# A change to a kernel

A Trainium2 kernel in raw Bass. Each change is traced through the code before it is run; then its result is given, and at the end why.

## The inputs

The reference program's inputs, by name, type and shape:

~~~text
x: float32 [32, 128, 128]
cond_256: float32 [32, 32]
cond_64: float32 [32, 64]
L0_cond_input_basis: float32 [32, 128]
L0_cond_mode_to_rank: float32 [32, 64]
L0_cond_output_basis: float32 [64, 128]
L0_attn_W_q: float32 [128, 128]
L0_attn_W_k: float32 [128, 128]
L0_attn_W_v: float32 [128, 128]
L0_attn_W_o: float32 [128, 128]
L0_attn_gn_weight: float32 [128]
L0_attn_gn_bias: float32 [128]
L0_cond2_rms_w: float32 [128]
L0_cond2_wg_W: float32 [128, 8]
L0_cond2_wg_b: float32 [8]
L0_cond2_gg_W: float32 [32, 8]
L0_cond2_gg_b: float32 [8]
L0_cond2_W1: float32 [8, 128, 256]
L0_cond2_b1: float32 [8, 256]
L0_cond2_W2: float32 [8, 256, 256]
L0_cond2_b2: float32 [8, 256]
L0_cond2_W3: float32 [8, 256, 128]
L0_cond2_b3: float32 [8, 128]
L0_ffn_w_gate: float32 [8, 128]
L0_ffn_W1: float32 [8, 128, 512]
L0_ffn_b1: float32 [8, 512]
L0_ffn_W2: float32 [8, 512, 128]
L0_ffn_b2: float32 [8, 128]
L1_cond_Wqkv: float32 [384, 128]
L1_cond_bqkv: float32 [384]
L1_cond_Wout: float32 [128, 128]
L1_cond_bout: float32 [128]
L1_cond_Wc1: float32 [128, 160]
L1_cond_bc1: float32 [128]
L1_cond_Wc2: float32 [16, 128]
L1_cond_bc2: float32 [16]
L1_cond_We1: float32 [128, 32]
L1_cond_be1: float32 [128]
L1_cond_We2: float32 [128, 128]
L1_cond_be2: float32 [128]
L1_cond_ln_g: float32 [128]
L1_cond_ln_b: float32 [128]
L1_attn_Wq: float32 [128, 1024]
L1_attn_Wk: float32 [128, 1024]
L1_attn_Wv: float32 [128, 1024]
L1_attn_Wb: float32 [128, 8]
L1_attn_Wa: float32 [128, 8]
L1_attn_A_log: float32 [8]
L1_attn_dt_bias: float32 [8]
L1_attn_Wg: float32 [128, 1024]
L1_attn_o_norm_w: float32 [128]
L1_attn_Wo: float32 [1024, 128]
L1_attn_W_fc: float32 [128, 512]
L1_attn_W_proj: float32 [512, 128]
L1_cond2_q_right: float32 [4, 32]
L1_cond2_spectral_gate: float32 [1, 1, 1, 32]
L1_ffn_W_in: float32 [128, 512]
L1_ffn_b_in: float32 [512]
L1_ffn_W_out: float32 [512, 128]
L1_ffn_b_out: float32 [128]
~~~

## The kernel

This version passes the check below. Parts that the changes do not touch are left out, as marked.

~~~python
from contextlib import ExitStack
import concourse.bass as bass
import numpy as np
from concourse import mybir
B = 32
T = 128
D = 128
GB = 4
GROUPS = B // GB
GT = GB * T
NE = 8
HALVES = 2
# ... lines 13 to 20 left out
AX = mybir.AxisListType
class Chain:
    def __init__(self, eng, sem):
        self.eng, self.sem, self.base, self.n = eng, sem, 0, 0
    def turn(self, it, per_turn, before=0):
        self.base, self.n = it * per_turn + before, 0
    def link(self, ins):
        ins.then_inc(self.sem, 1)
        self.n += 1
        self.eng.wait_ge(self.sem, self.base + self.n)
class Memory:
# ... lines 32 to 37 left out
    def sb(self, name, shape, dt=F32):
        return self.ctx.enter_context(self.nc.sbuf_tensor(f"{self.stage}_{name}", shape, dt))
    def ps(self, name, shape, dt=F32):
        return self.ctx.enter_context(self.nc.psum_tensor(f"{self.stage}_{name}", shape, dt))
    def sem(self, name):
        self.sems.append(self.nc.alloc_semaphore(f"{self.stage}_{name}"))
        return self.sems[-1]
# ... lines 45 to 47 left out
SLOTS = 256
TILES = 2 * B * T // SLOTS + NE - 1
# ... lines 50 to 53 left out
def router(m):
# ... lines 55 to 64 left out
    for s in ("logits", "shifted", "exp", "picked", "counted", "placed", "rows_kept"):
        g[s] = m.sem("gate_" + s)
    g["scattered"] = [m.sem(f"scattered{i}") for i in range(PR)]
# ... lines 68 to 75 left out
def gate_shift(nc, ch, g):
    ch.link(nc.vector.tensor_reduce(g["mx"][:], g["lg"][:], AX.X, ALU.max))
    nc.vector.tensor_tensor(g["lg"][:], g["lg"][:], over_experts(g["mx"][:]),
                            ALU.subtract).then_inc(g["shifted"], 1)
# ... lines 80 to 82 left out
def gate_pick(nc, dve, ch, g, c, n):
# ... lines 84 to 86 left out
        last = nc.vector.max(g["t8"][:, b, :], c["e"][:, n * GB + b, :])
# ... lines 88 to 91 left out
        last = nc.vector.match_replace(g["rest"][:, b, :], g["t8"][:, b, :], c["e"][:, n * GB + b, :], 2.0)
    ch.link(last)
    nc.vector.tensor_scalar(g["kept"][:].rearrange("p e b -> p b e"), g["rest"][:, :, 0:NE], 1.5, None, ALU.is_ge).then_inc(g["picked"], 1)
def gate_count(nc, pe, g, w, n, out):
    pe.wait_ge(g["picked"], n + 1)
# ... lines 97 to 99 left out
    nc.tensor.matmul(out[:, 0:NE * GB], w["ones"][:], by_pair, start=True, stop=True)
    nc.tensor.matmul(out[:, NE * GB:2 * NE * GB], w["below"][:], by_pair, start=True, stop=True).then_inc(g["counted"], 1)
def gate_place(nc, dve, ch, g, c, n, counts):
# ... lines 103 to 108 left out
    dve.wait_ge(g["picked"], n + 1)
# ... lines 110 to 131 left out
def tile_tables(nc, ch, g, w, c):
    shape = [128, TILES, NE]
# ... lines 134 to 136 left out
    ch.link(nc.vector.tensor_tensor(g["over"][:], g["cnt"][:].unsqueeze(2).to_broadcast([128, NE, 16]),
                                    w["steps"][:].unsqueeze(1).to_broadcast([128, NE, 16]), ALU.is_gt))
# ... lines 139 to 141 left out
    ch.link(nc.vector.tensor_tensor(g["first"][:], g["ends"][:], g["tiles"][:], ALU.subtract))
# ... lines 143 to 162 left out
    ch.link(nc.vector.tensor_tensor(c["no_token"][:], w["spare"][:], c["no_token"][:], ALU.subtract))
def pair_weights(nc, ch, c, one, total):
    by_block = lambda ap: ap.rearrange("p e b -> p b e")
    ex = c["e"][:, :, 0:NE]
    ch.link(nc.vector.tensor_reduce(total[:], ex, AX.X, ALU.add))
    ch.link(nc.vector.reciprocal(total[:], total[:]))
    for k in range(2):
        ch.link(nc.vector.tensor_tensor(by_block(one[:]), by_block(c["pos"][:]), c["place"][:, k, :].unsqueeze(2).to_broadcast([128, B, NE]), ALU.is_equal))
        ch.link(nc.vector.tensor_tensor(by_block(one[:]), by_block(one[:]), ex, ALU.mult))
        ch.link(nc.vector.tensor_reduce(c["weight"][:, k, :], by_block(one[:]), AX.X, ALU.add))
    ch.link(nc.vector.tensor_tensor(c["weight"][:], c["weight"][:], total[:].unsqueeze(1).to_broadcast([128, 2, B]), ALU.mult))
def mixing_basis(nc, w, c, dram, start_loads):
# ... lines 175 to 282 stand in the diff
    EPS_GN, EPS_RMS = 1e-5, 1e-6
    with ExitStack() as ctx:
        m = Memory(nc, ctx, "ret")
        xT = c["x1T"]
        proj = m.sb("proj", [K, GT])
        hid = m.sb("hid", [R, GT])
# ... lines 289 to 291 left out
        vm = m.sb("vm", [128, 2, GB, HQ * (D + 8)])
# ... lines 293 to 296 left out
        spread = m.sb("spread", [128, GB])
        gmean = m.sb("gmean", [128, GB])
        scale = m.sb("scale", [128, GB])
# ... lines 300 to 307 left out
        g = router(m)
        s_ps = [m.ps(f"sp{i}", [128, HQ, T]) for i in range(HQ)]
        y_ps = [m.ps(f"yp{i}", [128, GT]) for i in range(2)]
# ... lines 311 to 317 stand in the diff
             "primed", "proj_made", "proj_kept", "hid_made", "hid_kept", "q_made", "q_kept", "k_made", "k_kept",
             "v_made", "v_kept", "qm_made", "s_made", "p_made", "raw_kept", "p3_made", "y_made", "means", "mean_made", "spreads",
             "var_made", "affine", "yn_kept", "o_made", "x1_kept", "sq_kept", "turned", "gn_var", "gn_root", "gate_seen", "late_seen", "rms_var", "rms_root",
             "chain", "pool_chain"))
        HD = HQ - 1
        def of_cond(ap, u):
            return ap[:, of_group(u)].unsqueeze(2)
        def own_heads(rows):
            return rows.rearrange("p (k x) -> p k x", k=HQ)[:, :, 0:D].rearrange("p k (q y) -> p k q y", q=HQ)[:, :, :, 0:8]
# ... lines 327 to 334 stand in the diff
                ch = Chain(pool, pool_chain)
                def mask(u, b):
                    pool.wait_ge(raw_kept, u * GB + b + 2)
# ... lines 338 to 340 left out
                def norm_root(n):
                    pool.wait_ge(gn_var, n + 1)
                    nc.gpsimd.tensor_tensor(scale[:], scale[:], minus_half[:], ALU.pow).then_inc(gn_root, 1)
# ... lines 344 to 349 stand in the diff
                    if u < GROUPS:
                        mask(u, 0)
                    if 0 <= r < GROUPS:
# ... lines 353 to 366 left out
            def _(pe):
                def project_1(v):
                    pe.wait_ge(x_in[v], 16)
# ... lines 370 to 373 left out
                    nc.tensor.matmul(xa[0:K, :], w["ibT"][:], xT[:, v, :], start=True, stop=True).then_inc(proj_made, 1)
                def project_2(v):
                    pe.wait_ge(proj_kept, v + 1)
                    nc.tensor.matmul(xa[0:R, :], c["mtr"][:], proj[:], start=True, stop=True).then_inc(hid_made, 1)
                def project_q(v):
                    pe.wait_ge(hid_kept, v + 1)
                    nc.tensor.matmul(xa[:], c["obw"][:, 0:D], hid[:], start=True, stop=True).then_inc(q_made, 1)
                def project_k(v, h):
                    if v >= 2:
                        pe.wait_ge(yn_kept, v - 1)
                    nc.tensor.matmul(y_ps[h][:], c["obw"][:, D:2 * D], hid[:], start=True, stop=True).then_inc(k_made, 1)
# ... lines 385 to 387 left out
                        last = nc.tensor.matmul(xa[:, b * T:(b + 1) * T], hid[:, b * T:(b + 1) * T], c["obw"][:, 2 * D:3 * D],
                                                start=True, stop=True)
                    last.then_inc(v_made, 1)
                def scores(u, half, b):
# ... lines 392 to 396 left out
                    for i in range(HQ):
                        rows = slice(i * 32, (i + 1) * 32)
# ... lines 399 to 416 left out
                def norm_var(n):
                    pe.wait_ge(spreads, n + 1)
                    nc.tensor.matmul(tb[:, 8:8 + GB], w["by8"][:], spread[:], start=True, stop=True).then_inc(var_made, 1)
# ... lines 420 to 425 left out
                        last = nc.tensor.transpose(tb[:, b * T:(b + 1) * T], xT[:, n, b * T:(b + 1) * T], w["ident"][:])
# ... lines 427 to 433 left out
                        last = nc.tensor.matmul(xa[:, b * NE:(b + 1) * NE], xT[:, m, b * T:(b + 1) * T], c["wg1"][:], start=True, stop=True)
# ... lines 435 to 483 left out
            def _(act):
# ... lines 485 to 494 left out
                def keep_raw(u, b):
                    act.wait_ge(s_made, u * GB * HQ + b * HQ + HQ)
                    nc.scalar.copy(pT[:, b % 2, HD * HQ:, :], s_ps[HD][:]).then_inc(raw_kept, 1)
                def norm(n, h):
                    act.wait_ge(affine, n + 1)
                    for b in range(GB):
                        last = nc.scalar.activation(yn[:, b * T:(b + 1) * T], y_ps[h][:, b * T:(b + 1) * T], ACT.Identity,
                                                    bias=shift[:, b:b + 1], scale=scale[:, b:b + 1])
                    last.then_inc(yn_kept, 1)
                def keep_rows(n):
# ... lines 505 to 515 left out
                    nc.scalar.copy(g["pairs"][:, n % PR, :, :, D], w["pair"][:, of_group(n), :]).then_inc(g["rows_kept"], 1)
                act.sem_inc(raw_kept, 1)
                act.wait_ge(primed, 2)
# ... lines 519 to 541 left out
            def _(dve):
                ch = Chain(dve, chain)
                def keep_proj(v):
                    dve.wait_ge(proj_made, v + 1)
                    nc.vector.tensor_tensor(proj[:].rearrange("p (b t) -> p b t", t=T), xa[0:K, :].rearrange("p (b t) -> p b t", t=T),
                                            of_cond(w["condTp"], v).to_broadcast([K, GB, T]), ALU.mult).then_inc(proj_kept, 1)
                def keep_hid(v):
                    dve.wait_ge(hid_made, v + 1)
                    nc.vector.tensor_tensor(hid[:].rearrange("p (b t) -> p b t", t=T), xa[0:R, :].rearrange("p (b t) -> p b t", t=T),
                                            of_cond(w["rankTp"], v).to_broadcast([R, GB, T]), ALU.mult).then_inc(hid_kept, 1)
# ... lines 552 to 577 left out
                def norm_spread(u):
# ... lines 579 to 582 left out
                    nc.vector.tensor_tensor(spread[:], dev[:], mv[:, :, 1], ALU.add).then_inc(spreads, 1)
                def norm_affine(u):
                    dve.wait_ge(var_made, u + 1)
                    nc.vector.tensor_scalar(scale[:], tb[:, 8:8 + GB], EPS_GN, None, ALU.add).then_inc(gn_var, 1)
# ... lines 587 to 591 left out
                def residual(n):
                    dve.wait_ge(o_made, n + 1)
                    nc.vector.tensor_tensor(xT[:, n, :], tb[:], xT[:, n, :], ALU.add).then_inc(x1_kept, 1)
# ... lines 595 to 605 left out
                def gate_norm(n):
                    dve.wait_ge(rms_root, n + 1)
                    dve.wait_ge(gate_seen, n + 1)
                    ch.link(nc.vector.tensor_tensor(g["lg"][:], seen[:, 0:GB * NE].rearrange("p (b e) -> p b e", e=NE), over_experts(rms[:]), ALU.mult))
# ... lines 610 to 617 stand in the diff
                keep_q(0)
                keep_k(0, 0)
                decay(0, 0)
                for u in range(GROUPS + 2):
# ... lines 622 to 674 left out
        nc.gpsimd.indirect_dma_start(results, bass.IndirectOffsetOnAxis(ap=aim[:, t % AR, j:j + 1], axis=0),
                                     y[:, t % YS, j, :], None).then_inc(stored[t % YS], 16)
# ... lines 677 to 679 left out
def tiles_first(nc, m, w, c, dram, E2, loaded_2):
# ... lines 681 to 687 left out
    xT = m.sb("xT", [128, 2, SLOTS])
# ... lines 689 to 695 left out
    gathered = [m.sem(f"gathered{i}") for i in range(XR)]
    stored = [m.sem(f"stored{i}") for i in range(YS)]
    aimed, chain = m.sem("aimed"), m.sem("chain")
    turned, x_kept, staged, h1_made, h1_kept, h2_made, h2_kept, y_made, y_kept = (
        m.sem(s) for s in ("turned", "x_kept", "staged", "h1_made", "h1_kept", "h2_made", "h2_kept", "y_made", "y_kept"))
# ... lines 701 to 714 left out
    def tensor(pe):
        def turn(t):
            pe.wait_ge(gathered[t % XR], 16 * (t // XR + 1))
            if t >= 2:
                pe.wait_ge(x_kept, t - 1)
            for j in range(2):
                last = nc.tensor.transpose(xT_ps[t % 2][:, j * 128:(j + 1) * 128], xg[:, t % XR, j, 0:D], w["ident"][:])
            last.then_inc(turned, 1)
        def first_layer(t):
# ... lines 724 to 727 left out
            for i in range(HT):
                nc.tensor.matmul(h1_ps[t % 2][:, i, :], W1(t, i), xT[:, t % 2, :], start=True, stop=True).then_inc(h1_made, 1)
# ... lines 730 to 755 left out
    def scalar(act):
        def first_layer(t):
            if t >= 2:
                act.wait_ge(h2_made, HT * (t - 1))
            for i in range(HT):
                act.wait_ge(h1_made, HT * (t + 1))
                nc.scalar.activation(h1[:, t % 2, i, :], h1_ps[t % 2][:, i, :], ACT.Relu, bias=b1(t, i)).then_inc(h1_kept, 1)
        def second_layer(t):
            if t >= 2:
                act.wait_ge(y_made, t - 1)
            for i in range(HT):
                act.wait_ge(h2_made, HT * (t + 1))
                nc.scalar.activation(h2[:, t % 2, i, :], h2_ps[t % 2][:, i, :], ACT.Relu, bias=b2(t, i)).then_inc(h2_kept, 1)
# ... lines 769 to 773 left out
    def vector(dve):
        ch = Chain(dve, chain)
        def stage_weights(t):
# ... lines 777 to 779 left out
            nc.vector.tensor_copy(wt[:, t % WR, :], w["E1"][:, bass.ds(e, 1), :].squeeze(1)).then_inc(staged, 1)
        def keep_x(t):
# ... lines 782 to 784 left out
            nc.vector.tensor_copy(xT[:, t % 2, :], xT_ps[t % 2][:, 0:SLOTS]).then_inc(x_kept, 1)
# ... lines 786 to 811 left out
def field_basis(nc, m, w, c, dram, banks):
# ... lines 813 to 827 left out
    first, r_kept, fp_made, var, root, normed, turned, turn_kept, logits, peak, exps, fa, stored, chain = (
        m.sem("f_" + s) for s in ("first", "r_kept", "fp_made", "var", "root", "normed", "turned", "turn_kept",
# ... lines 830 to 834 left out
    def tensor(pe):
        nc.tensor.matmul(c1_ps[:], w["Wc1cT"][:], w["condT"][:], start=True, stop=True)
        nc.tensor.matmul(r_ps[:], w["We1T"][:], w["condT"][:], start=True, stop=True).then_inc(first, 1)
        pe.wait_ge(r_kept, 1)
        nc.tensor.matmul(fp_ps[:], r[:], w["We2T"][:], start=True, stop=False)
        nc.tensor.matmul(fp_ps[:], w["ones"][0:1, 0:B], w["be2"][:], start=False, stop=True).then_inc(fp_made, 1)
        pe.wait_ge(normed, 1)
        nc.tensor.transpose(fpT_ps[:], fp[:], w["ident"][0:B, 0:B]).then_inc(turned, 1)
        pe.wait_ge(turn_kept, 1)
        nc.tensor.matmul(fa_ps[:], fpT[:], w["peT"][:], start=True, stop=True).then_inc(logits, 1)
    def scalar(act):
        nc.scalar.activation(c["expA"][:], w["Alog"][:], ACT.Exp)
        act.wait_ge(var, 1)
        nc.scalar.activation(rstd[:], rstd[:], ACT.Sqrt).then_inc(root, 1)
        act.wait_ge(peak, 1)
        nc.scalar.activation(e[:], fa_ps[:], ACT.Exp, bias=mx[:], accum_out=z[:]).then_inc(exps, 1)
    def vector(dve):
        ch = Chain(dve, chain)
# ... lines 853 to 886 left out
def combine_first(nc, m, w, c, dram, loaded_2, banks, stored, YS):
# ... lines 888 to 895 left out
    weighed, mixed, turned, m_kept, lg_kept, chain = (m.sem("mix_" + s) for s in ("weighed", "mixed", "turned", "m_kept", "lg_kept", "chain"))
# ... lines 897 to 908 left out
    def tensor(pe):
        def turn(u):
            pe.wait_ge(mixed, u + 1)
            if u >= 2:
                pe.wait_ge(m_kept, u - 1)
            for b in range(GB):
                last = nc.tensor.transpose(turn_ps[u % 2][:, b * T:(b + 1) * T], g["pairs"][:, u % PR, b, 0, 0:D], w["ident"][:])
            last.then_inc(turned, 1)
# ... lines 917 to 952 left out
        ch = Chain(dve, chain)
# ... lines 954 to 1003 left out
def tiles_second(nc, m, w, c, dram):
# ... lines 1005 to 1011 left out
    xT = m.sb("xT", [128, 2, SLOTS])
# ... lines 1013 to 1019 left out
    aimed, chain = m.sem("aimed"), m.sem("chain")
    turned, x_kept, staged, h_made, h_kept, y_made, y_kept = (
        m.sem(s) for s in ("turned", "x_kept", "staged", "h_made", "h_kept", "y_made", "y_kept"))
# ... lines 1023 to 1033 left out
    def tensor(pe):
        def turn(t):
            pe.wait_ge(gathered[t % XR], 16 * (t // XR + 1))
            if t >= 2:
                pe.wait_ge(x_kept, t - 1)
            for j in range(2):
                last = nc.tensor.transpose(xT_ps[t % 2][:, j * 128:(j + 1) * 128], xg[:, t % XR, j, 0:D], w["ident"][:])
            last.then_inc(turned, 1)
# ... lines 1042 to 1073 left out
        ch = Chain(dve, chain)
# ... lines 1075 to 1107 left out
def combine_second(nc, m, w, c, dram, turn_ps, stored, YS):
    YR = 3
    yt = m.sb("yt", [128, YR, GB, 2, D])
    rows = m.sb("rows", [128, 2, GB, D])
# ... lines 1112 to 1115 left out
    weighed, mixed, turned, x_kept, padded, primed = (m.sem("mix_" + s) for s in ("weighed", "mixed", "turned", "x_kept", "padded", "primed"))
# ... lines 1117 to 1137 left out
                last = nc.tensor.transpose(turn_ps[u % 2][:, b * T:(b + 1) * T], rows[:, u % 2, b, :], w["ident"][:])
# ... lines 1139 to 1148 left out
            nc.vector.tensor_tensor(x2T[:, u % 2, :], turn_ps[u % 2], c["x1T"][:, u, :], ALU.add).then_inc(x_kept, 1)
# ... lines 1150 to 1181 left out
def field_attention(nc, w, c, dram):
    NH, HQ, GH = 16, 4, 8
    SCALE = HEAD_DIM ** -0.5
    EPS = 1e-6
    with ExitStack() as ctx:
        m = Memory(nc, ctx, "field")
        xT = m.sb("xT", [128, 2, GT])
        qT = m.sb("qT", [128, 2, GT])
# ... lines 1190 to 1192 left out
        vm = m.sb("vm", [128, 2, GB, HQ * (D + 8)])
# ... lines 1194 to 1217 left out
        raw = m.sb("raw", [128, GB, 2 * GH])
# ... lines 1219 to 1229 left out
        x_in = [m.sem(f"x_in{i}") for i in range(2)]
# ... lines 1231 to 1239 left out
        with nc.Block() as block:
# ... lines 1241 to 1275 left out
            def _(pool):
# ... lines 1277 to 1307 left out
                def root(u):
# ... lines 1309 to 1311 left out
                    nc.gpsimd.tensor_tensor(dg[:], w["ident"][:].unsqueeze(1).to_broadcast([128, GB, T]),
                                            r[:].unsqueeze(2).to_broadcast([128, GB, T]), ALU.mult).then_inc(s["dg_made"], 1)
# ... lines 1314 to 1339 left out
            def _(pe):
# ... lines 1341 to 1360 left out
                def scores(n, half, b, pair, group):
# ... lines 1362 to 1366 left out
                    for i in (2 * pair, 2 * pair + 1):
                        rows = slice(i * 32, (i + 1) * 32)
                        nc.tensor.matmul(s_ps[i][:], qT[rows, half, b * T:(b + 1) * T], km[rows, half, :, b * T:(b + 1) * T],
                                         start=True, stop=True).then_inc(s["s_made"], 1)
                def turn(n, slot, i):
                    pe.wait_ge(s["exps"], n * HQ + i + 1 + EXPS0)
                    pe.wait_ge(s["pt_kept"], n * HQ + i - 1 + TURNED0)
                    for k in range(HQ):
                        last = nc.tensor.transpose(pt_ps[i % 2][:, k, :], p[:, slot, i * HQ + k, :], w["ident"][:])
                    last.then_inc(s["turned"], 1)
# ... lines 1377 to 1387 left out
                        last = nc.tensor.transpose(xa[:, b * T:(b + 1) * T], fe[:, h, b, :, :].rearrange("p h d -> p (h d)"), w["ident"][:])
# ... lines 1389 to 1402 left out
                    nc.tensor.matmul(xa[:], w["ones"][:], dg[:].rearrange("p b t -> p (b t)"), start=True, stop=True).then_inc(s["rt_made"], 1)
# ... lines 1404 to 1408 left out
                        last = nc.tensor.transpose(bank[0:GB * GH, at:at + T], al[:, g, :, :].rearrange("p b h -> p (b h)"), w["ident"][:])
# ... lines 1410 to 1544 left out
            def _(dve):
# ... lines 1546 to 1628 left out
                before = ch.n
                LINKS = 2
# ... lines 1631 to 1673 left out
def delta_rule(nc, w, dram, x3, late, start_late, late_in):
    H, HH = 8, 4
    BL, NB = 32, 4
    AHEAD = RING = 8
# ... lines 1678 to 1687 left out
    with ExitStack() as ctx:
# ... lines 1689 to 1711 left out
        prod = m.sb("prod", [128, BL * BL // 4])
# ... lines 1713 to 1729 left out
        n_ps = m.ps("np", [128, GT])
# ... lines 1731 to 1765 left out
        with nc.Block() as block:
# ... lines 1767 to 1887 left out
            def _(pe):
# ... lines 1889 to 1893 left out
                def project_kq(p, units):
                    for u in units:
# ... lines 1896 to 1900 left out
                        ps = x_ps[h // HH][:, h % HH, :]
# ... lines 1902 to 1970 left out
                        last = nc.tensor.transpose(w_ps[:, j, :], og[:, h, :], w["ident"][:])
# ... lines 1972 to 2008 left out
                def step(t, k):
                    r, q, p, before, g = Row(t, k), Row(t, k + AHEAD), Row(t, k + AHEAD + 1), Row(t, k - 1), group_of(t, k)
# ... lines 2011 to 2082 left out
            def _(act):
# ... lines 2084 to 2136 left out
                def step(t, k):
                    r, p, before, g = Row(t, k), Row(t, k + AHEAD + 1), Row(t, k - 1), group_of(t, k)
# ... lines 2139 to 2180 left out
            def _(pool):
                ch = Chain(pool, s["inverting"])
                def inverses(p, lanes=slice(0, 128), late=None):
# ... lines 2184 to 2191 left out
                    own = dd[lanes, :, :]
                    ch.link(nc.gpsimd.tensor_tensor(own, ll[lanes, :, :].rearrange("p j i -> p i j"), minus[lanes, :].unsqueeze(2).to_broadcast([n, BL, BL]), ALU.mult))
                    ch.link(nc.gpsimd.tensor_tensor(own.rearrange("p i j -> p (i j)")[:, 0:BL * BL:BL + 1], w["ones"][lanes, 0:BL], w["ones"][lanes, 0:BL], ALU.mult))
# ... lines 2195 to 2220 left out
                before = ch.n
# ... lines 2222 to 2234 left out
            def _(dve):
# ... lines 2236 to 2262 left out
                def solve(r, wave):
# ... lines 2264 to 2266 left out
                    for pair, g in pieces(wave):
                        rows, two, at = slice(g * BL, (g + 1) * BL), slice(2 * pair, 2 * pair + 2), slice(2 * pair % HH, 2 * pair % HH + 2)
# ... lines 2269 to 2343 left out
                def step(t, k):
                    r, q, before, g = Row(t, k), Row(t, k + AHEAD), Row(t, k - 1), group_of(t, k)
# ... lines 2346 to 2380 left out
                ch.link(nc.vector.tensor_copy(eye[:], w["ident"][:].unsqueeze(1).to_broadcast([128, H, T])))
                nc.vector.tensor_scalar(w["dWo"][:], w["dWo"][:], w["onw"][:], None, ALU.mult).then_inc(s["folded"], 1)
# ... lines 2383 to 2392 left out
                before = ch.n
# ... lines 2394 to 2396 left out
def last_layer(nc, w, dram, x3):
# ... lines 2398 to 2401 left out
    with ExitStack() as ctx:
# ... lines 2403 to 2424 left out
        out_stored = [m.sem(f"out_stored{i}") for i in range(2)]
# ... lines 2426 to 2428 left out
        s = {n: m.sem(n) for n in names}
        pieces = lambda g: 2 if g == 0 else 1
        before = lambda g: sum(pieces(i) for i in range(g))
        def parts(g, first):
            return [slice(first + i * 2 // pieces(g), first + (i + 1) * 2 // pieces(g)) for i in range(pieces(g))]
        with nc.Block() as block:
            @block.sync
            def _(sp):
                sp.dma_start(xp[:], dram["xpT"][GROUPS, :, :]).then_inc(s["x_in"], 16)
                sp.dma_start(xs[:], dram["x2T"][GROUPS, :, :]).then_inc(s["x_in"], 16)
# ... lines 2439 to 2444 left out
            def _(pe):
# ... lines 2446 to 2451 left out
                def spread(k):
                    pe.wait_ge(s["peak_made"], k + 1)
                    nc.tensor.matmul(s_ps[0:1, 0:128], peak[:], w["ident"][:], start=True, stop=True).then_inc(s["peak_turned"], 1)
                    pe.wait_ge(s["one_made"], k + 1)
                    nc.tensor.matmul(s_ps[:, 128:129], w["ones"][0:1, :], one[:], start=True, stop=True).then_inc(s["one_spread"], 1)
# ... lines 2457 to 2463 left out
                def output(g):
                    if g > 1:
                        pe.wait_ge(s["o_kept"], g - 1)
                    for i in range(pieces(g)):
                        for high in range(2):
                            pe.wait_ge(s["t_high" if high else "t_low"], before(g) + i + 1)
                            for j in range(*parts(g, 2 * high)[i].indices(HT)):
                                first, final = i == 0 and high == 0 and j == 0, j == HT - 1
# ... lines 2472 to 2475 left out
                pe.wait_ge(s["x_in"], 32)
# ... lines 2477 to 2496 left out
            def _(act):
                def keep_xr(g):
                    act.wait_ge(s["xr_made"], g + 1)
                    nc.scalar.copy(xr[:, g, :], turn_ps[g % 2][:]).then_inc(s["xr_kept"], 1)
# ... lines 2501 to 2505 left out
                def round_low(g):
                    for i, part in enumerate(parts(g, 0)):
                        act.wait_ge(s["t_low_made"], before(g) + i + 1)
                        nc.scalar.activation(f2[:, g % 3, part, :], f2[:, g % 3, part, :], ACT.Identity, bias=shift[:]).then_inc(s["t_low"], 1)
                keep_xr(0)
                act.wait_ge(s["x_in"], 32)
# ... lines 2512 to 2522 left out
                act.wait_ge(s["scaled"], 1)
# ... lines 2524 to 2528 left out
            def _(pool):
                def round_high(g):
                    for i, part in enumerate(parts(g, 2)):
                        pool.wait_ge(s["t_high_made"], before(g) + i + 1)
                        nc.gpsimd.tensor_tensor(f2[:, g % 3, part, :], f2[:, g % 3, part, :],
                                                shift[:].unsqueeze(2).to_broadcast([128, part.stop - part.start, GT]), ALU.add).then_inc(s["t_high"], 1)
                pool.wait_ge(s["x_in"], 32)
# ... lines 2536 to 2548 left out
            def _(dve):
                ch = Chain(dve, s["chain"])
                def peak_of_xr(g):
                    dve.wait_ge(s["xr_kept"], g + 1)
                    nc.vector.tensor_reduce(am[:, g:g + 1], xr[:, g, :], AX.X, ALU.max, apply_absolute_value=True).then_inc(s["am_made"], 1)
                def scale(k):
# ... lines 2555 to 2558 left out
                    nc.vector.tensor_reduce(one[:], s_ps[0:1, 0:128], AX.X, ALU.max).then_inc(s["one_made"], 1)
# ... lines 2560 to 2587 left out
                nc.vector.reciprocal(r2[:], r2[:]).then_inc(s["r2_made"], 1)
# ... lines 2589 to 2598 left out
                scale(0)
                ch.link(nc.vector.tensor_scalar(gsc[:], w["in_scale"][:], sc[:, 0:1], None, ALU.mult))
                nc.vector.reciprocal(gsc[:], gsc[:]).then_inc(s["scaled"], 1)
# ... lines 2602 to 2605 left out
                scale(1)
                ch.link(nc.vector.reciprocal(isc[:], sc[:, 1:2]))
# ... lines 2608 to 2610 left out
                round_hidden(2)
                for g in range(GROUPS):
                    output(g)
                    if g + 3 < GROUPS:
# ... lines 2615 to 2621 stand in the diff
           "pair": (128, B, 2), "steps": (128, 16),
           "region": (128, NE), "region_tile": (128, NE), "slot": (128, 2), "spare": (128, TILES, 2)}
EXPERTS_2 = {"E2": (128, NE, PACKED)}
ROUTED = {"e": ((128, B, 2 * NE), F32), "pos": ((128, NE, B), F32), "place": ((128, 2, B), F32), "weight": ((128, 2, B), F32),
          "owner": ((1, TILES), I32), "where": ((1, TILES), I32), "valid": ((128, TILES, 2), F32), "no_token": ((128, TILES, 2), F32),
          "x1T": ((128, GROUPS, GT), F32)}
FIELDS = {"Wc1cT": (32, 128), "Wc1xT": (128, 128), "We1T": (32, 128), "We2T": (128, 128), "be2": (1, 128), "be1": (128, 1),
          "bc1": (128, 1), "lng": (32, 128), "lnb": (32, 128), "peT": (128, 128), "Alog": (128, 8), "WqT1": (128, 128),
          "WkT1": (128, 128), "WvT1": (128, 128), "bq": (128, 1), "bk": (128, 1), "bvb": (128, 128), "bvc": (128, 1), "Wc2T": (128, 16),
          "bc2b": (128, 16), "WoutT": (128, 128), "bout": (128, 1), "eps6": (128, 1), "Wba": (128, 16), "dtb": (128, 8)}
DELTA = {"dWq": (128, 1024), "dWk": (128, 1024), "dWv": (128, 1024), "dWg": (128, 1024), "dWo": (128, 8, 128),
         "onw": (128, 1), "offblock": (128, 128), "headrow": (128, 2, 32), "headpick": (128, 8)}
LAST = {"Wfc": (128, 512), "Wproj": (128, 4, 128), "qleft_all": (128, 32), "qright": (128, 4), "qleft": (128, 4),
# ... lines 2635 to 2641 stand in the diff
    dram = {"xT": I["xT"], "outT": outT}
    for name, shape in (("x2T", (GROUPS + 3, 128, GT)), ("pairs", (NE * CAP, ROW)),
                        ("y1", (2 * B * T + TILES * SLOTS, D)), ("y2", (2 * B * T + TILES * SLOTS, D)), ("fa", (B, T)),
                        ("aT", (GROUPS + 2, 128, GT)), ("hT", (GROUPS + 2, 128, GT)), ("beta", (GROUPS + 2, T, 32)),
# ... lines 2646 to 2657 stand in the diff
        for k in names:
            for name in sets[k]:
                sp.dma_start(w[name][:], I[name]).then_inc(loaded[k], 16)
# ... lines 2661 to 2666 stand in the diff
            def _(sp):
                if not started:
                    start(sp, k)
                sp.wait_ge(loaded[k], 16 * len(sets[k]))
    with ExitStack() as layer1:
        place(layer1, SHARED)
        place(layer1, DELTA)
        with ExitStack() as field:
            for name, shape in KEPT.items():
                c[name] = field.enter_context(nc.sbuf_tensor(f"c_{name}", shape, F32))
            place(field, HEADS)
            place(field, FIELDS)
            with ExitStack() as layer0:
                place(layer0, EXPERTS)
                for name, (shape, dt) in ROUTED.items():
                    c[name] = layer0.enter_context(nc.sbuf_tensor(f"c_{name}", shape, dt))
                with ExitStack() as mixing:
# ... lines 2684 to 2691 stand in the diff
                experts_second(nc, w, c, dram)
            field_attention(nc, w, c, dram)
        arrived("delta")
        x3 = layer1.enter_context(nc.sbuf_tensor("w_x3", (128, GROUPS, GT), F32))
        late = layer1.enter_context(nc.sbuf_tensor("w_late", (128, sum(int(np.prod(shape[1:])) for shape in LAST.values())), F32))
        for name, shape in TURNED.items():
            w[name] = layer1.enter_context(nc.sbuf_tensor(f"w_{name}", shape, F32))
        at = 0
        for name, shape in LAST.items():
            size = int(np.prod(shape[1:]))
            w[name] = late[:, at:at + size] if len(shape) == 2 else late[:, at:at + size].rearrange("p (a b) -> p a b", b=shape[2])
# ... lines 2703 to 2705 left out
def laid_out(i):
    f = np.float32
    turned = lambda z: np.ascontiguousarray(z.T)
    column = lambda z: z[:, None]
    tiles = lambda z, n: z.reshape(n, 128, -1).transpose(1, 0, 2)
    rows = lambda z, n=128: np.broadcast_to(z[None], (n, z.shape[0]))
    behind = lambda z: np.concatenate([z, np.zeros((z.shape[0], GB), f)], 1)
    eye = np.eye(128, dtype=f)
    head, pos, block = np.arange(128) // 8, np.arange(T), np.arange(T) // 32
    a = {}
    xT = i["x"].reshape(GROUPS, GT, D).transpose(0, 2, 1)
# ... lines 2717 to 2722 stand in the diff
    a["wgb"], a["ggb"] = i["L0_cond2_wg_b"][None], i["L0_cond2_gg_b"][None]
    a["by8"] = ((head[:, None] == head[None]) / 8).astype(f)
    a["WoT"], a["gnw"], a["gnb"] = turned(i["L0_attn_W_o"]), column(i["L0_attn_gn_weight"]), column(i["L0_attn_gn_bias"])
    gamma = (1 - 2.0 ** (-5.0 - head))[:, None]
    a["grown"] = np.stack([gamma ** pos / np.sqrt(8.0), gamma ** -pos.astype(np.float64)], 1).astype(f)
    a["causal"] = (pos[None] >= pos[:, None]).astype(f)
    a["inquarter"] = (head[:, None] % 4 == np.arange(4)[None]).astype(f)
    a["condTp"], a["rankTp"] = behind(i["cond_256"].T), behind(i["cond_64"].T)
    across = lambda z: np.broadcast_to(z[None], (128,) + z.shape)
    a["E1"] = np.concatenate([i["L0_cond2_W1"].transpose(1, 0, 2), i["L0_cond2_W2"].reshape(NE, 2, 128, 256).transpose(2, 0, 1, 3).reshape(128, NE, 512),
                              i["L0_cond2_W3"].reshape(NE, 2, 128, D).transpose(2, 0, 1, 3).reshape(128, NE, 256)]
                             + [i["L0_cond2_" + k].reshape(NE, 2, 128).transpose(2, 0, 1) for k in ("b1", "b2")] + [across(i["L0_cond2_b3"])], 2)
    a["E2"] = np.concatenate([i["L0_ffn_W1"].transpose(1, 0, 2), i["L0_ffn_W2"].reshape(NE, 4, 128, D).transpose(2, 0, 1, 3).reshape(128, NE, 512),
                              i["L0_ffn_b1"].reshape(NE, 4, 128).transpose(2, 0, 1), across(i["L0_ffn_b2"])], 2)
    a["wg2"] = turned(i["L0_ffn_w_gate"])
    a["below"], a["count"] = (pos[:, None] < pos[None]).astype(f), rows(pos.astype(f))
# ... lines 2739 to 2748 left out
    inv = f(10000.0) ** np.repeat(np.arange(0, D, 2, dtype=f) / f(D), 2)
# ... lines 2750 to 2765 left out
    spread = lambda q: q[part].transpose(0, 2, 1).reshape(128, 4)
# ... lines 2767 to 2776 left out
def kernel(**inputs):
# ... lines 2778 to 2782 left out
    I = {k: nc.dram_tensor(f"in_{k}_dram", shape, F32, kind="ExternalInput").ap() for k, shape in INPUTS.items()}
# ... lines 2784 to 2787 left out
~~~

## The check

Each version is built for the chip and then run in the instruction-level simulator with its race detector on. The run must end, and the outputs must be finite and agree with the reference within bounds. A version can fail by a data race, a semaphore race, a deadlock, NaN or inf, wrong values, a read of memory that it has not written, or a refusal by the build. The simulator fills memory that was never written with NaN and refuses most reads of bytes that still belong to an earlier tile.

## Change 1, to the kernel above

~~~diff
--- before.py
+++ after.py
@@ -175,108 +175,100 @@
     K, R = 32, 64
     with ExitStack() as ctx:
         m = Memory(nc, ctx, "basis")
-        a = m.sb("a", [R + K, R])
-        cols = m.sb("cols", [R + K, R])
-        diag = m.sb("diag", [R, 2, R])
-        rp = m.sb("rp", [R + K, 1])
-        fac = m.sb("fac", [R + K, 1])
-        cross = m.sb("cross", [R + K, 1])
-        row1 = m.sb("row1", [R + K, R])
-        qs = m.sb("qs", [R + K, R])
-        q0 = m.sb("q0", [K, R])
-        prod = m.sb("prod", [K, R])
-        sgn = m.sb("sgn", [K, R])
+        rows = [m.sb("rows_low", [K, R + K]), m.sb("rows_high", [K, R])]
+        rawT = m.sb("rawT", [K, 2, K])
+        bc = m.sb("bc", [K, R + K])
+        over = [m.sb(f"over{i}", [K, K]) for i in range(2)]
+        own = m.sb("own", [K, 2, K])
+        inv = m.sb("inv", [K, 2])
+        root = m.sb("root", [K, 2])
+        fac = m.sb("fac", [K, 1])
+        scaled = m.sb("scaled", [K, R])
+        prod = m.sb("prod", [K, 2, K])
+        sgn = m.sb("sgn", [K, 2])
+        qT = m.sb("qT", [K, 2, K])
         gg = m.sb("gg", [K, B, NE])
         bias = m.sb("bias", [1, NE])
         brow = m.sb("brow", [1, B, NE])
-        gram_ps = m.ps("gramp", [R, R])
-        row_ps = m.ps("rowp", [R + K, 2, R])
+        low_ps = m.ps("lowp", [K, R])
+        high_ps = m.ps("highp", [K, K])
+        cut_ps = m.ps("cutp", [K, R])
         obw_ps = m.ps("obwp", [R, 3 * D])
-        sum_ps = m.ps("sump", [K, R])
         gb_ps = m.ps("gbp", [128, B * NE])
-        gram, folded, picked, spread, moved, products, sums, gate_rows, gate_bias, roots, emptied, chain, done = (
-            m.sem(s) for s in ("gram", "folded", "picked", "spread", "moved", "products", "sums",
-                               "gate_rows", "gate_bias", "roots", "emptied", "chain", "done"))
-        LINKS = 7
+        gram, folded, gate_rows, gate_bias, scaled_made, cut, inverted, roots, emptied, chain, pool_chain = (
+            m.sem(s) for s in ("gram", "folded", "gate_rows", "gate_bias", "scaled", "cut", "inverted", "roots", "emptied",
+                               "chain", "pool_chain"))
         with nc.Block() as block:
             @block.sync
             def _(sp):
-                sp.dma_start(a[R:R + K, :], w["raw_dram"]).then_inc(moved, 16)
                 start_loads(sp)
-                sp.wait_ge(done, 1)
-                sp.dma_start(q0[:], qs[R:R + K, :]).then_inc(moved, 16)
             @block.gpsimd
             def _(pool):
+                ch = Chain(pool, pool_chain)
+                ch.link(nc.gpsimd.tensor_tensor(bias[:], w["wgb"][:], w["ggb"][:], ALU.add))
+                nc.gpsimd.tensor_copy(brow[:], bias[:].unsqueeze(1).to_broadcast([1, B, NE]))
+                nc.gpsimd.tensor_tensor(gg[:], w["condT"][:].unsqueeze(2).to_broadcast([K, B, NE]),
+                                        w["ggW"][:].unsqueeze(1).to_broadcast([K, B, NE]), ALU.mult).then_inc(gate_rows, 1)
                 nc.gpsimd.memset(c["none"][:], 0.0).then_inc(emptied, 1)
+                nc.gpsimd.memset(c["gball"][:, 0:GB, :], 0.0)
             @block.scalar
             def _(act):
+                nc.scalar.activation(c["wg1"][:], w["wg1"][:], ACT.Identity, scale=w["rms_w"][:])
                 act.wait_ge(emptied, 1)
                 for k in range(FILLS):
                     act.dma_start(dram["pairs"].rearrange("(k p n) r -> k p (n r)", k=FILLS, p=128)[k, :, :], c["none"][:]).then_inc(c["filled"], 16)
-                act.wait_ge(spread, R // 2 + 1)
-                nc.scalar.activation(qs[:], row_ps[:, 0, :], ACT.Sqrt).then_inc(roots, 1)
+                act.wait_ge(folded, 1)
+                nc.scalar.copy(c["obw"][:], obw_ps[:])
+                act.wait_ge(gate_bias, 1)
+                nc.scalar.copy(c["gball"][:, GB:, :].rearrange("p b e -> p (b e)"), gb_ps[:])
+                act.wait_ge(inverted, 1)
+                nc.scalar.activation(root[:], inv[:], ACT.Sqrt).then_inc(roots, 1)
             @block.tensor
             def _(pe):
-                nc.tensor.matmul(gram_ps[:], w["raw"][:], w["raw"][:], start=True, stop=True).then_inc(gram, 1)
+                nc.tensor.matmul(low_ps[:], w["raw"][:, 0:K], w["raw"][:], start=True, stop=True)
+                nc.tensor.matmul(high_ps[:], w["raw"][:, K:R], w["raw"][:, K:R], start=True, stop=True).then_inc(gram, 1)
                 nc.tensor.matmul(obw_ps[:], w["OBT"][:], w["WqkvT"][:], start=True, stop=True).then_inc(folded, 1)
                 pe.wait_ge(gate_rows, 1)
                 nc.tensor.matmul(gb_ps[:], w["ones"][0:K, :], gg[:].rearrange("p b e -> p (b e)"), start=True, stop=False)
                 nc.tensor.matmul(gb_ps[:], w["ones"][0:1, :], brow[:].rearrange("p b e -> p (b e)"),
                                  start=False, stop=True).then_inc(gate_bias, 1)
-                with pe.Fori(0, R // 2 + 1) as turn:
-                    pe.wait_ge(picked, turn + 1)
-                    nc.tensor.matmul(row_ps[:].rearrange("p c r -> p (c r)"), w["ones"][0:R, 0:R + K],
-                                     diag[:].rearrange("p c r -> p (c r)"), start=True, stop=True).then_inc(spread, 1)
-                pe.wait_ge(products, 1)
-                nc.tensor.matmul(sum_ps[:], w["ones"][0:K, 0:K], prod[:], start=True, stop=True).then_inc(sums, 1)
+                pe.wait_ge(scaled_made, 1)
+                nc.tensor.matmul(cut_ps[:], rows[0][:, K:R], scaled[:], start=True, stop=True).then_inc(cut, 1)
             @block.vector
             def _(dve):
                 ch = Chain(dve, chain)
-                nc.vector.tensor_scalar(c["wg1"][:], w["wg1"][:], w["rms_w"][:], None, ALU.mult)
-                ch.link(nc.vector.tensor_tensor(bias[:], w["wgb"][:], w["ggb"][:], ALU.add))
-                nc.vector.tensor_copy(brow[:], bias[:].unsqueeze(1).to_broadcast([1, B, NE]))
-                nc.vector.tensor_tensor(gg[:], w["condT"][:].unsqueeze(2).to_broadcast([K, B, NE]),
-                                        w["ggW"][:].unsqueeze(1).to_broadcast([K, B, NE]), ALU.mult).then_inc(gate_rows, 1)
+                def eliminate(half):
+                    t, width = rows[half], rows[half].shape[1]
+                    for j in range(K):
+                        ch.link(nc.vector.stream_shuffle(bc[:, j:width], t[:, j:width], [j] * K))
+                        ch.link(nc.vector.reciprocal(over[half][:, j:j + 1], bc[:, j:j + 1]))
+                        if j + 1 < K:
+                            ch.link(nc.vector.scalar_tensor_tensor(fac[:], t[:, j:j + 1], over[half][:, j:j + 1], w["pivots"][:, j:j + 1],
+                                                                   ALU.mult, ALU.mult))
+                            ch.link(nc.vector.scalar_tensor_tensor(t[:, j + 1:], bc[:, j + 1:width], fac[:], t[:, j + 1:], ALU.mult, ALU.add))
+                    ch.link(nc.vector.tensor_tensor(own[:, half, :], over[half][:], w["ident"][0:K, 0:K], ALU.mult))
+                nc.vector.transpose(rows[0][:, R:], w["raw"][:, 0:K])
+                nc.vector.transpose(rows[1][:, K:], w["raw"][:, K:])
+                nc.vector.transpose(rawT[:].rearrange("p h k -> p (h k)"), w["raw"][:])
                 dve.wait_ge(gram, 1)
-                ch.link(nc.vector.scalar_tensor_tensor(a[0:R, :], w["ident"][0:R, 0:R], 1e-4, gram_ps[:], ALU.mult, ALU.add))
-                dve.wait_ge(folded, 1)
-                nc.vector.tensor_copy(c["obw"][:], obw_ps[:])
-                nc.vector.memset(c["gball"][:, 0:GB, :], 0.0)
-                dve.wait_ge(gate_bias, 1)
-                nc.vector.tensor_copy(c["gball"][:, GB:, :].rearrange("p b e -> p (b e)"), gb_ps[:])
-                dve.wait_ge(moved, 16)
-                before = ch.n
-                def eliminate(turn):
-                    col = [bass.ds(turn * 2 + j, 1) for j in range(2)]
-                    nc.vector.tensor_tensor(diag[:], w["ident"][0:R, 0:R].unsqueeze(1).to_broadcast([R, 2, R]),
-                                            a[0:R, bass.ds(turn * 2, 2)].unsqueeze(2).to_broadcast([R, 2, R]), ALU.mult).then_inc(picked, 1)
-                    ch.link(nc.vector.tensor_copy(cols[:, col[0]], a[:, col[0]]))
-                    dve.wait_ge(spread, turn + 1)
-                    ch.link(nc.vector.reciprocal(rp[:], row_ps[:, 0, col[0]]))
-                    nc.vector.tensor_copy(row1[:], row_ps[:, 1, :])
-                    nc.vector.scalar_tensor_tensor(fac[:], cols[:, col[0]], -1.0, rp[:], ALU.mult, ALU.mult)
-                    ch.link(nc.vector.scalar_tensor_tensor(cross[:], row_ps[:, 0, col[1]], -1.0, rp[:], ALU.mult, ALU.mult))
-                    nc.vector.scalar_tensor_tensor(row1[:], row_ps[:, 0, :], cross[:], row1[:], ALU.mult, ALU.add)
-                    ch.link(nc.vector.scalar_tensor_tensor(a[:], row_ps[:, 0, :], fac[:], a[:], ALU.mult, ALU.add))
-                    nc.vector.tensor_copy(cols[:, col[1]], a[:, col[1]])
-                    ch.link(nc.vector.reciprocal(rp[:], row1[:, col[1]]))
-                    ch.link(nc.vector.scalar_tensor_tensor(fac[:], cols[:, col[1]], -1.0, rp[:], ALU.mult, ALU.mult))
-                    ch.link(nc.vector.scalar_tensor_tensor(a[:], row1[:], fac[:], a[:], ALU.mult, ALU.add))
-                with dve.Fori(0, R // 4) as pair:
-                    ch.turn(pair, 2 * LINKS, before)
-                    for k in range(2):
-                        eliminate(pair * 2 + k)
-                ch.turn(0, 0, before + R // 2 * LINKS)
-                nc.vector.tensor_tensor(diag[:, 0, :], w["ident"][0:R, 0:R], cols[0:R, :], ALU.mult).then_inc(picked, 1)
+                nc.vector.scalar_tensor_tensor(rows[1][:, 0:K], w["ident"][0:K, 0:K], 1e-4, high_ps[:], ALU.mult, ALU.add)
+                ch.link(nc.vector.scalar_tensor_tensor(rows[0][:, 0:R], w["ident"][0:K, 0:R], 1e-4, low_ps[:], ALU.mult, ALU.add))
+                eliminate(0)
+                ch.link(nc.vector.tensor_reduce(inv[:, 0:1], own[:, 0, :], AX.X, ALU.add))
+                nc.vector.tensor_scalar(scaled[:], rows[0][:, K:], inv[:, 0:1], None, ALU.mult).then_inc(scaled_made, 1)
+                ch.link(nc.vector.tensor_tensor(prod[:, 0, :], rows[0][:, R:], rawT[:, 0, :], ALU.mult))
+                dve.wait_ge(cut, 1)
+                ch.link(nc.vector.tensor_tensor(rows[1][:], rows[1][:], cut_ps[:], ALU.subtract))
+                eliminate(1)
+                nc.vector.tensor_reduce(inv[:, 1:2], own[:, 1, :], AX.X, ALU.add).then_inc(inverted, 1)
+                ch.link(nc.vector.tensor_tensor(prod[:, 1, :], rows[1][:, K:], rawT[:, 1, :], ALU.mult))
+                ch.link(nc.vector.tensor_reduce(sgn[:], prod[:], AX.X, ALU.add))
+                ch.link(nc.vector.tensor_scalar(sgn[:], sgn[:], 0.0, 2.0, ALU.is_ge, ALU.mult))
                 dve.wait_ge(roots, 1)
-                ch.link(nc.vector.reciprocal(qs[:], qs[:]))
-                nc.vector.tensor_tensor(qs[:], qs[:], cols[:], ALU.mult).then_inc(done, 1)
-                dve.wait_ge(moved, 32)
-                nc.vector.tensor_tensor(prod[:], q0[:], w["raw"][:], ALU.mult).then_inc(products, 1)
-                dve.wait_ge(sums, 1)
-                ch.link(nc.vector.tensor_scalar(sgn[:], sum_ps[:], 0.0, 2.0, ALU.is_ge, ALU.mult))
-                ch.link(nc.vector.tensor_scalar(sgn[:], sgn[:], -1.0, None, ALU.add))
-                nc.vector.tensor_tensor(c["mtr"][:], sgn[:], q0[:], ALU.mult).then_inc(done, 1)
+                ch.link(nc.vector.scalar_tensor_tensor(sgn[:], sgn[:], -1.0, root[:], ALU.add, ALU.mult))
+                nc.vector.tensor_scalar(qT[:, 0, :], rows[0][:, R:], sgn[:, 0:1], None, ALU.mult)
+                ch.link(nc.vector.tensor_scalar(qT[:, 1, :], rows[1][:, K:], sgn[:, 1:2], None, ALU.mult))
+                nc.vector.transpose(c["mtr"][:], qT[:].rearrange("p h k -> p (h k)"))
 def retention(nc, w, c, dram, landed):
     NH, HQ = 16, 4
     K, R = 32, 64
@@ -311,7 +303,7 @@
         xa = m.ps("xa", [128, GT])
         tb = m.ps("tb", [128, GT])
         logit_ps, count_ps = xa[:, 0:GB * NE], xa[:, 64:64 + 2 * GB * NE]
-        x_in = [m.sem(f"x_in{u}") for u in range(GROUPS)]
+        x_in = c["x_in"]
         (primed, proj_made, proj_kept, hid_made, hid_kept, q_made, q_kept, k_made, k_kept, v_made, v_kept, qm_made,
          s_made, p_made, raw_kept, p3_made, y_made, means, mean_made, spreads, var_made, affine, yn_kept, o_made, x1_kept, sq_kept, turned,
          gn_var, gn_root, gate_seen, late_seen, rms_var, rms_root, chain, pool_chain) = (m.sem(s) for s in (
@@ -327,8 +319,6 @@
         with nc.Block() as block:
             @block.sync
             def _(sp):
-                for u in range(GROUPS):
-                    sp.dma_start(xT[:, u, :], dram["xT"][u, :, :]).then_inc(x_in[u], 16)
                 landed(sp)
             @block.gpsimd
             def _(pool):
@@ -344,6 +334,7 @@
                 def gate_root(n):
                     pool.wait_ge(rms_var, n + 1)
                     nc.gpsimd.tensor_tensor(rms[:], rms[:], minus_half[:], ALU.pow).then_inc(rms_root, 1)
+                nc.gpsimd.memset(vm[:], 0.0).then_inc(primed, 2)
                 ch.link(nc.gpsimd.memset(minus_half[:], -0.5))
                 for u in range(GROUPS + 4):
                     n, r, q = u - 1, u - 2, u - 4
@@ -610,8 +601,6 @@
                     ch.link(nc.vector.tensor_tensor(g["lg"][:], g["lg"][:], c["gball"][:, GB + n * GB:GB + (n + 1) * GB, :], ALU.add))
                     gate_shift(nc, ch, g)
                 gate_prime(nc, ch, g, w, c)
-                nc.vector.memset(vm[:], 0.0).then_inc(primed, 2)
-                dve.wait_ge(primed, 2)
                 dve.sem_inc(p_made, HD)
                 keep_proj(0)
                 keep_hid(0)
@@ -2615,7 +2604,7 @@
                         round_hidden(g + 3)
 SHARED = {"ident": (128, 128), "ones": (128, 128), "mean": (128, 128)}
 HEADS = {"inquarter": (128, 4), "condT": (32, 32)}
-MIXING = {"raw": (32, 64), "OBT": (128, 64), "WqkvT": (128, 384), "wg1": (128, 8), "rms_w": (128, 1), "wgb": (1, 8),
+MIXING = {"raw": (32, 64), "pivots": (32, 32), "OBT": (128, 64), "WqkvT": (128, 384), "wg1": (128, 8), "rms_w": (128, 1), "wgb": (1, 8),
           "ggb": (1, 8), "ggW": (32, 8), "ibT": (128, 32), "by8": (128, 128), "WoT": (128, 128),
           "gnw": (128, 1), "gnb": (128, 1), "grown": (128, 2, 128), "causal": (128, 128), "condTp": (32, 36), "rankTp": (64, 36)}
 EXPERTS = {"E1": (128, NE, PACKED), "wg2": (128, 8), "below": (128, 128), "count": (128, 128),
@@ -2635,7 +2624,7 @@
         "right_sign": (128, 4), "left_sign": (128, 4), "sgate": (128, 1), "same": (128, 128), "WinT": (128, 4, 128),
         "Wout2": (128, 4, 128), "bin": (128, 4), "bout2": (128, 1)}
 TURNED = {"win": (128, 4, 128), "rotT": (128, 128), "in_scale": (128, 4)}
-BASIS = ("raw", "OBT", "WqkvT", "ones", "wg1", "rms_w", "wgb", "ggb", "condT", "ggW", "ident")
+BASIS = ("raw", "pivots", "OBT", "WqkvT", "ones", "wg1", "rms_w", "wgb", "ggb", "condT", "ggW", "ident")
 KEPT = {"wg1": (128, 8), "obw": (64, 384), "gball": (128, GB + B, 8), "mtr": (32, 64), "c1b": (128, 2 * GB + B), "expA": (128, 8), "bqs": (128, 1)}
 INPUTS = {"xT": (GROUPS + 2, 128, GT), **SHARED, **HEADS, **MIXING, **EXPERTS, **EXPERTS_2, **FIELDS, **DELTA, **LAST}
 def program(nc, I, outT):
@@ -2646,12 +2635,14 @@
                         ("alpha", (GROUPS + 2, 32, T)), ("lanes", (2, 4, 32, 32, 32)), ("inverses", (2, 4, 32, 32, 32)),
                         ("xpT", (GROUPS + 2, 128, GT))):
         dram[name] = nc.dram_tensor(name, shape, F32, kind="Internal").ap()
-    w, c = {"raw_dram": I["raw"]}, {}
+    w, c = {}, {}
     def place(ctx, names):
         for name, shape in names.items():
             w[name] = ctx.enter_context(nc.sbuf_tensor(f"w_{name}", shape, F32))
     first = {**MIXING, **SHARED, **HEADS}
-    sets = {"basis": {name: first.pop(name) for name in BASIS}, "mixing": first, "experts": EXPERTS, "fields": FIELDS, "delta": DELTA, "last": LAST}
+    routing = {name: shape for name, shape in EXPERTS.items() if name != "E1"}
+    sets = {"basis": {name: first.pop(name) for name in BASIS}, "mixing": {**first, **routing}, "experts": {"E1": EXPERTS["E1"]}, "fields": FIELDS, "delta": DELTA, "last": LAST}
+    c["x_in"] = [nc.alloc_semaphore(f"x_in{u}") for u in range(GROUPS)]
     c["filled"], loaded_2 = nc.alloc_semaphore("filled"), nc.alloc_semaphore("experts_2_loaded")
     loaded = {k: nc.alloc_semaphore(f"{k}_loaded") for k in sets}
     def start(sp, *names):
@@ -2661,6 +2652,12 @@
     def landed(sp, *names):
         for k in names:
             sp.wait_ge(loaded[k], 16 * len(sets[k]))
+    def start_all(sp):
+        start(sp, "mixing")
+        for u in range(GROUPS):
+            sp.dma_start(c["x1T"][:, u, :], dram["xT"][u, :, :]).then_inc(c["x_in"][u], 16)
+        start(sp, "experts", "fields", "delta")
+        landed(sp, "mixing")
     def arrived(k, started=True):
         with nc.Block() as block:
             @block.sync
@@ -2684,8 +2681,7 @@
                     place(mixing, MIXING)
                     c["none"] = mixing.enter_context(nc.sbuf_tensor("c_none", (128, NE * CAP // FILLS // 128 * ROW), F32))
                     arrived("basis", started=False)
-                    mixing_basis(nc, w, c, dram, lambda sp: start(sp, "mixing", "experts", "fields", "delta"))
-                    arrived("mixing")
+                    mixing_basis(nc, w, c, dram, start_all)
                     retention(nc, w, c, dram, lambda sp: landed(sp, "experts", "fields"))
                 place(layer0, EXPERTS_2)
                 experts_first(nc, w, c, dram, I["E2"], loaded_2)
@@ -2717,6 +2713,7 @@
     a["xT"] = np.concatenate([xT, np.zeros((2, D, GT), f)])
     a["ident"], a["ones"], a["mean"] = eye, np.ones((128, 128), f), np.full((128, 128), 1 / D, f)
     a["condT"] = turned(i["cond_256"])
+    a["pivots"] = -(np.arange(32)[:, None] > np.arange(32)[None]).astype(f)
     a["raw"], a["OBT"], a["ibT"] = i["L0_cond_mode_to_rank"], turned(i["L0_cond_output_basis"]), turned(i["L0_cond_input_basis"])
     a["WqkvT"] = np.concatenate([i["L0_attn_W_" + k].T for k in "qkv"], 1)
     a["wg1"], a["rms_w"], a["ggW"] = i["L0_cond2_wg_W"], column(i["L0_cond2_rms_w"]), i["L0_cond2_gg_W"]
~~~

### Trace

1. The diff, hunk by hunk.
   - `mixing_basis`: new buffers `rows`, `rawT`, `bc`, `over`, `own`, `inv`, `root`, `fac`, `scaled`, `prod`, `sgn`, `qT`. PSUM is `low_ps`, `high_ps`, `cut_ps`, `obw_ps`, `gb_ps`. New semaphores are `scaled_made`, `cut`, `inverted`, `pool_chain`. Two SBUF-moving DMAs and the `Fori` loops go, and gate work moves to Pool and ACT.
   - `retention`: `x_in` becomes `c["x_in"]`; the x loads leave; the `vm` memset moves from DVE to Pool; `dve.wait_ge(primed, 2)` goes.
   - Tables: `pivots` (32,32) joins `MIXING` and `BASIS`; the routing constants move from set `experts` to `mixing`.
   - `start_all` issues the `mixing`, x, `experts`, `fields` and `delta` loads and waits for `mixing`; `arrived("mixing")` goes.
   - `laid_out` gains `a["pivots"]`.

2. PSUM. `obw_ps` is 384*4 = 1536 B and `gb_ps` 256*4 = 1024 B; the others are at most 256 B. Could small tensors share a bank and let one `start=True` or reader disturb another? The old order was 256 + 512 + 1536 = 2304 B, which unpadded would put one matmul output across a 2 KiB bank. The Trainium skill's PSUM page limits an output to one bank, so packed placement does not fit the code that ran. Five tensors then take five of eight banks.

3. Gram matmuls. `low_ps` = raw[:,0:32]^T raw gives [32,64]; `high_ps` = raw[:,32:64]^T raw[:,32:64] gives [32,32]. `gram` sits on the second, and matmuls complete in program order per the Trainium skill's TensorE page. DVE's `wait_ge(gram, 1)` covers both reads.

4. Fill of `rows`. The low tile is [32,96]: columns 0:64 are gram plus `1e-4` times `ident[0:K, 0:R]`, columns 64:96 are the transpose of raw[:,0:32]. The high tile is [32,64]: gram in 0:32, transposed raw in 32:64. Does `transpose(rawT, raw)` on [32,64] swap its blocks? The Trainium skill describes independently transposed 32x32 blocks, so block h stays at columns 32h. That is the layout `rawT[:, h, :]` wants.
   The three transposes and the first `scalar_tensor_tensor` carry no link; the link is on the later low fill. The VectorE queue is strict FIFO, and the old code linked `cross` after unlinked `row1` and `fac` in the same manner. Covered.

5. `eliminate(0)`, width 96. j=0: shuffle copies row 0 of columns 0:96 to all 32 partitions; `over[:,0]` = 1/d0; `fac` = t[:,0]*over*pivots[:,0]. `pivots` is `-(...).astype(f)`: the method call binds before the minus, so floats are negated, giving -1 for p>j and zero otherwise. Rows 1..31 get t - (t[p,0]/d0)*row0 in columns 1:96; row 0 keeps its value.
   j=15: columns 15:96 shuffled, 16:96 updated for rows 16..31. j=31: shuffle and reciprocal only. Every `over` column 0..31 is written, so the `own` product reads no unwritten byte. `own` picks 1/d_p on the diagonal and the reduce gives `inv`.
   Is any read of `bc`, `fac` or `t` unfenced? Each instruction in the loop is inside `ch.link`, which waits its own increment. None is.

6. Chain count: 31*4 + 2 + 1 = 127 per half, 254 for both, plus nine others = 263. Does that exceed a semaphore? `fields` has 25 names and is waited at 400 in the existing code. Closed by that number.

7. Schur step. `scaled` is `rows[0][:, K:]` (columns 32:96, 64 wide) times `inv[:,0:1]`, which was linked. PE waits `scaled_made` and forms `rows[0][:, K:R]`^T @ `scaled`: [32,64], sum of U_pi U_p*/d_p. Its first 32 columns correct gram and its last 32 correct raw^T, matching `rows[1]`. DVE meanwhile only reads `rows[0]` and writes `prod`. After `wait_ge(cut, 1)` the subtraction takes one PSUM input. Legal and ordered.

8. `eliminate(1)`, width 64: j=0 uses columns 0:64, j=31 uses 31:64. The `inv[:,1:2]` reduce increments `inverted`; column 0 was linked long before. ACT takes the square root of both columns into `root`, and DVE waits `roots` before using it. `sgn` goes to 0 or 2, then (sgn-1)*root = ±1/sqrt(d). `prod` has both halves linked before the reduce. The sign uses the unnormalised row; since 1/sqrt(d) is positive it equals the old sign of q0*raw. `qT[:,0]` is unlinked but followed by linked `qT[:,1]`; the transpose yields mode by rank, [32,64], the shape of `mtr`.

9. Could rounding differ enough to give a negative pivot or wrong values? Gram has rank at most 32, so the high pivots rest on `1e-4` and cancellation. The old elimination had the same cancellation through 32 successive subtractions; the new one subtracts one fp32-accumulated sum. No printed line makes it worse, but the data range is not printed, so a small risk stays.

10. Pool. `bias` is linked before `brow` reads it. `gate_rows` rides on `gg`, yet PE also reads `brow`. The warning about Q7 cores concerns cross-core reads by the next Pool instruction. Here `brow` is on partition 0, core 0, each core runs in order, and `gg` completes only when all cores are done. Ordered. No Pool operand is in PSUM.

11. ACT. `wg1` activation takes `scale=w["rms_w"][:]`, [128,1], loaded in `basis`. `obw` is copied after `folded`; `gball[:, GB:]` (256 columns) after `gate_bias`, disjoint from Pool's `0:GB` memset. These carry no increment; their readers are in the next Block. The old final write of `mtr` likewise raised `done` to 2 with no waiter, so the Block end already carried that order. ACT waits `emptied`, `folded`, `gate_bias`, `inverted`; PE waits `gate_rows` and `scaled_made`; none depends on a later ACT result except DVE's `roots`, after `inverted`. No cycle.

12. Loads. `start_all` writes `c["x1T"]`, placed in `layer0` before the basis stage, and retention's `xT` is that tensor. Each `x_in[u]` reaches 16 and PE still waits `x_in[v]` for 16. The name `x_in0` has no stage prefix, so it does not meet `field_x_in0`. The in-flight writes go to tensors that outlive the basis buffers. `landed(sp, "mixing")` replaces the removed block, and counts follow `len(sets[k])`, with E1 alone giving 16. Destination tiles for routing constants come from `place(layer0, EXPERTS)`, done earlier. `basis` now waits 12*16 = 192.

13. `vm`. Pool's memset raises `primed` by 2 and ACT waits `primed` at 2 before its loop. Does DVE write `vm` early now that its wait is gone? The printed DVE start is `keep_proj`, `keep_hid`, `keep_q`, `keep_k`, `decay`; the writer of `vm` is in left-out lines. The surviving ACT wait points to ACT, but that is not settled by print. The following link on `minus_half` finishes behind the memset in Pool's queue.

14. Space: `pivots` adds 128 B per partition in `mixing`, and the new basis buffers are small; the total cannot be formed.

15. Weighing. The riskiest new access is the cross-engine use of `rows[0]` and `scaled` by PE, closed by `pe.wait_ge(scaled_made, 1)` behind the linked `inv`. Residual risks are the dropped `primed` wait on DVE and the numerics of the high pivots. No failure was traced, so the forecast is a pass.

Verdict before the run: it passes the check (chance of passing: 84 in 100).

### Result

The version passed the check. It also gave the right result on a Trainium2 chip.

## Why change 1 passed

A near version read memory that it had not written, or went out of bounds:

~~~text
RuntimeError: Attempt to read data for sbuf tensor w_region (id: 58) accessed memory that's uninitialized
~~~

From that version to this one:

~~~diff
--- before.py
+++ after.py
@@ -2641,5 +2641,6 @@
             w[name] = ctx.enter_context(nc.sbuf_tensor(f"w_{name}", shape, F32))
     first = {**MIXING, **SHARED, **HEADS}
-    sets = {"basis": {name: first.pop(name) for name in BASIS}, "mixing": first, "experts": EXPERTS, "fields": FIELDS, "delta": DELTA, "last": LAST}
+    routing = {name: shape for name, shape in EXPERTS.items() if name != "E1"}
+    sets = {"basis": {name: first.pop(name) for name in BASIS}, "mixing": {**first, **routing}, "experts": {"E1": EXPERTS["E1"]}, "fields": FIELDS, "delta": DELTA, "last": LAST}
     c["x_in"] = [nc.alloc_semaphore(f"x_in{u}") for u in range(GROUPS)]
     c["filled"], loaded_2 = nc.alloc_semaphore("filled"), nc.alloc_semaphore("experts_2_loaded")
~~~

The place that could most easily have broken is the routing constants, `region` among them. Retention hands `w` to the gate code at its start with `gate_prime(nc, ch, g, w, c)`, whose body is left out.

The passing version puts every `EXPERTS` name except `E1` into the `mixing` set. `start_all` ends with `landed(sp, "mixing")`, which waits for `16 * len(sets[k])` inside the basis Block. That Block ends before retention starts, so `w["region"]` has landed.

The near version kept `"experts": EXPERTS`. `start_all` issues that set after the eight x loads and does not wait for it. Its only printed wait is `landed(sp, "experts", "fields")` on the sync engine inside retention's own Block, which holds back no other engine there. The message names `w_region` as uninitialized. The reading instruction is not named; a read in retention is likely.

The kernel before the change printed no earlier wait for `experts` either. Its `q0` move, queued on the sync engine behind the experts loads and waited for by DVE with `dve.wait_ge(moved, 32)`, likely gave the order.

The deciding rule comes from the code and the DMA page: data is known to have landed once the full semaphore count has arrived and the reader is ordered after that wait.

The trace in hindsight. Step 12 came nearest: it recounts 12*16 = 192 for `basis` and sees that `landed(sp, "mixing")` replaces the removed Block. It never asks which engine reads the moved routing constants before the wait on `experts`. Step 15 then calls `rows[0]` and `scaled` the riskiest access, so the real risk went unweighed.

Step 6 recounts correctly: 31*4 + 2 + 1 = 127, twice plus 9 = 263. Step 13 rested on left-out lines for the writer of `vm`; the pass settles in the simulator that no unordered access was found there, and the check and the chip result settle the numeric doubt of step 9 for this test's inputs.

To carry over. When a change reorders loads, shortens the stage before them or regroups the sets that share a semaphore, list each loaded tensor's first reader and find a wait that shows the tensor landed and that is ordered before that reader; a wait inside the reader's own Block on another engine does not hold it back unless that engine signals afterwards and the reader waits for the signal.
